# A change to a kernel

A Trainium2 kernel in raw Bass. Each change is traced through the code before it is run; then its result is given, and at the end why.

## The inputs

From the reference program:

~~~python
kernel_name = 'mk_macaron_d1_jaxref_r8_10a83b'
~~~

The reference program's inputs, by name, type and shape:

~~~text
L0_attn_x: float32 [16, 512, 128]
L0_attn_Wq: float32 [128, 128]
L0_attn_bq: float32 [128]
L0_attn_Wk: float32 [128, 128]
L0_attn_bk: float32 [128]
L0_attn_Wv: float32 [128, 128]
L0_attn_bv: float32 [128]
L0_attn_Wo: float32 [128, 128]
L0_attn_bo: float32 [128]
L0_attn_rel_emb: float32 [511, 8]
L0_ffn_ln_gamma: float32 [128]
L0_ffn_ln_beta: float32 [128]
L0_ffn_router_w: float32 [8, 128]
L0_ffn_gate_up_w: float32 [8, 768, 128]
L0_ffn_down_w: float32 [8, 128, 384]
L0_ffn_shared_gate_up_w: float32 [256, 128]
L0_ffn_shared_down_w: float32 [128, 128]
~~~

## The kernel

This version passes the check below. Parts that the changes do not touch are left out, as marked.

~~~python
from contextlib import ExitStack
import numpy as np
import concourse.bass as bass
from concourse import mybir
F32 = mybir.dt.float32
F32R = mybir.dt.float32r
BF16 = mybir.dt.bfloat16
I32 = mybir.dt.int32
U32 = mybir.dt.uint32
ALU = mybir.AluOpType
ACT = mybir.ActivationFunctionType
AX = mybir.AxisListType.X
P = 128
D = 128
B, L = 16, 512
TOK = B * L
NT = TOK // P
JT = L // P
NB = NT // JT
E, FF, SFF = 8, 384, 128
TOPK = 2
FC = FF // P
TR = 2 * P
REG = TOK + TR
ET = (TOPK * TOK) // TR + E - 1
DX = D + 1
NPAD = (TR // P) * E
SPARE = NPAD + (TR // P) * (ET - (TOPK * TOK) // TR)
# ... lines 29 to 31 left out
H, HD = 16, 8
# ... lines 33 to 35 left out
NQ = L // A8
GT = 16
# ... lines 38 to 44 left out
NS = 4
# ... lines 46 to 57 left out
def wait(eng, *pairs):
    pairs = [(s, v) for s, v in pairs if not (isinstance(v, int) and v <= 0)]
    for _, v in pairs:
        if not isinstance(v, int):
            eng.compute_val(v)
    for s, v in pairs:
        eng.wait_ge(s, v)
class Step:
    def __init__(self, lap, r, u=4):
        self.i, self.r, self.u = lap, r, u
    def n(self, off=0):
        return self.i * self.u + (self.r + off)
    def slot(self, off=0, ring=4):
        return (self.r + off) % ring
    def lap(self, off=0, ring=4):
        return self.i * (self.u // ring) + (self.r + off) // ring
    def pairs(self, off):
        return self.i * 2 + ((self.r + off) // 2 + 1)
    def pair(self, off):
        return (self.r + off) // 2 % 2
    def on(self, off, count):
        return not isinstance(self.i, int) or 0 <= self.n(off) < count
def run_steps(eng, first, last, loop_from, loop_to, emit, u=4):
    for s in range(first, loop_from):
# ... lines 82 to 87 left out
class Chain:
    def __init__(self, eng, sem, base=0):
        self.eng, self.sem, self.base, self.k = eng, sem, base, 0
    def __call__(self, ins):
        ins.then_inc(self.sem, 1)
        self.k += 1
    def hold(self, k=None):
        wait(self.eng, (self.sem, self.base + (self.k if k is None else k)))
def flat(ap):
    return ap.rearrange("p a b -> p (a b)")
def build(nc, T):
    with ExitStack() as top:
        def sb(ctx, name, shape, dt=F32):
            return ctx.enter_context(nc.sbuf_tensor(name, shape, dt))
        def ps(ctx, name, shape):
            return ctx.enter_context(nc.psum_tensor(name, shape, F32))
        def dram(name, shape):
            return nc.dram_tensor(name, shape, F32).ap()
        XR = sb(top, "residual", [P, NT, D])
        ident = sb(top, "ident", [P, P])
        mhalf = sb(top, "minus_half", [P, JT])
        eps = sb(top, "eps", [P, JT])
        gam = sb(top, "gamma_col", [P, 1])
        bet = sb(top, "beta_col", [P, 1])
        xd = dram("dispatched", [E * REG + (SPARE - NPAD) * P, DX])
        yd = dram("expert_out", [(TOPK * NT + SPARE) * P, D])
        rec = dram("qkv_record", [B, P, REC])
        otd = dram("attn_out_T", [B, P, L])
# ... lines 116 to 122 stand in the diff
                                ("wv", [P, D], F32), ("bq", [P, 1], F32), ("bk", [P, 1], F32), ("bv", [P, 1], F32),
                                ("relw", [P, RELW], F32), ("mask", [P, A8], F32), ("maskp", [P, A8], F32),
                                ("sel", [P, P], F32)):
            K[name] = sb(top, "c_" + name, shape, dt)
        K["batch0"] = sb(top, "c_batch0", [P, 7 * L])
        K["KT0"] = K["batch0"][:, 0:2 * L].rearrange("p (c n) -> p c n", c=2)
        K["QA0"], K["QB0"] = (K["batch0"][:, k * L:(k + 2) * L].rearrange("p (c a t) -> p c a t", c=2, a=A8) for k in (2, 4))
        K["VT0"] = K["batch0"][:, 6 * L:]
        K["Os"] = [sb(top, f"c_Os{q}", [P, L]) for q in range(4)]
        K["s_os"] = [top.enter_context(nc.semaphore(f"attn_in{q}")) for q in range(4)]
        K["s_in0"] = top.enter_context(nc.semaphore("qkv_in0"))
# ... lines 134 to 136 left out
def ffn(K, tag, last):
    nc, sb = K["nc"], K["sb"]
    with ExitStack() as c:
        R = dict(
            DD=sb(c, tag + "_pdiff", [P, NT]),
            G1=sb(c, tag + "_gate1", [P, NT]),
            G2=sb(c, tag + "_gate2", [P, NT]),
# ... lines 144 to 151 left out
def route(K, tag, R, add_attention):
    nc, T, sb, ps, XR, ident, gam, bet, mhalf, eps, xd, yd = (
        K[k] for k in ("nc", "T", "sb", "ps", "XR", "ident", "gam", "bet", "mhalf", "eps", "xd", "yd"))
    rT, w8, erow, sgT, suT, sdT, tid, lower, tau, trib, onesb, zero, wo, Os = (
        K[k] for k in ("rT", "w8", "erow", "sgT", "suT", "sdT", "tid", "lower", "tau", "trib", "onesb", "zero", "wo", "Os"))
    DD, G1, G2, run, tab, Wh, Wl, Wd = (R[k] for k in ("DD", "G1", "G2", "run", "tab", "Wh", "Wl", "Wd"))
    first = not add_attention
    xtag, tag = tag + "x", tag + "d"
    NS = TR // P
    XR8, YR = 8, 24
    WCH = E * 2 * FF // NB
    NR = 8
    with ExitStack() as c:
        Wf = [sb(c, f"{tag}_Wgu{q}", [P, WCH]) for q in range(2)]
        if first:
# ... lines 167 to 169 left out
        mv = sb(c, tag + "_mv", [P, NT, 2])
        rs = sb(c, tag + "_rs", [P, NT])
# ... lines 172 to 176 left out
        n0 = [[sb(c, f"{tag}_n0{k}{q}", [P, JT, DX]) for q in range(NR)] for k in range(TOPK)]
# ... lines 178 to 183 left out
        idx = sb(c, tag + "_idx", [P, TOPK, NT], U32)
# ... lines 185 to 187 left out
        e2 = sb(c, tag + "_e2", [P, NT])
        sh = sb(c, tag + "_sh", [P, NT])
# ... lines 190 to 192 left out
        to = [sb(c, f"{xtag}_to{q}", [P, NS], U32) for q in range(YR)]
# ... lines 194 to 199 left out
        Xs = [late[:, 2 * TR + q * NS * DX:2 * TR + (q + 1) * NS * DX].rearrange("p (g d) -> p g d", g=NS) for q in range(XR8)]
        xsg, xh = ([act6[:, (2 * k + q) * FC * TR:(2 * k + q + 1) * FC * TR].rearrange("p (c n) -> p c n", c=FC)
                    for q in range(2)] for k in range(2))
        homes = Os + [flat(n0[k][q][:]) for q in range(4) for k in range(TOPK)]
        Ys = [home[:, x * TR:(x + 1) * TR].rearrange("p (g d) -> p g d", g=NS) for home in homes for x in range(2)]
        bank = [ps(c, f"{tag}_bank{q}", [P, L]) for q in range(8)]
        psT, psL, psR, psG, psU = bank[0:2], bank[2], bank[3], bank[4], bank[5]
        psY, psE = (bank[q][:].rearrange("p (j d) -> p j d", j=JT) for q in (6, 7))
        psX, xY = (bank[q][:, 0:TR].rearrange("p (g n) -> p g n", g=NS) for q in (0, 6))
        psGU = [[bank[q][:].rearrange("p (u n) -> p u n", u=2) for q in three] for three in ((1, 2, 3), (7, 4, 5))]
        gate_at, up_at = ((0, 0), (0, 1), (1, 0)), ((2, 0), (2, 1), (1, 1))
        S = Sems(nc, c, tag)
# ... lines 212 to 218 stand in the diff
        if add_attention:
            s_os = K["s_os"]
            s_o, s_oa = S("oproj"), S("oadded")
        else:
            s_xa = [S(f"x_in{q}") for q in range(3)]
            s_late, s_w0 = S("late"), S("w_first")
        SX = Sems(nc, c, xtag)
        s_ld = [SX(f"in{q}") for q in range(4)]
# ... lines 227 to 237 stand in the diff
            row = eng.value_load(row0[0:1, e:e + 1], min_val=0, max_val=E * REG - TR)
            eng.dma_start(xd[bass.ds(row, TR), :], pads[TR * e:TR * e + TR, :]).then_inc(s_x, 16)
        def expert(eng, s, off):
            return eng.value_load(tab[0:1, 0, bass.ds(s.n(off), 1)], min_val=0, max_val=E - 1)
        block = c.enter_context(nc.Block())
        @block.sync
        def _(sp):
            def load_weights(k):
                wait(sp, (s_lo, k - 1))
                sp.dma_start(Wf[k % 2][:], T["WguT"][:, WCH * k:WCH * k + WCH]).then_inc(s_wf[k % 2], 16)
            def load_attention(k):
                wait(sp, (s_o, k - 3))
                sp.dma_start(Os[k % 4][:], K["otd"][k:k + 1, :, :].rearrange("a p n -> (a p) n")).then_inc(s_os[k % 4], 16)
            def load_late():
                for k, t in (("wo", "WoT"), ("bob", "bo"), ("wq", "WqT"), ("wk", "WkT"), ("wv", "WvT"), ("bq", "bq"),
                             ("bk", "bk"), ("bv", "bv"), ("mask", "maska"), ("maskp", "maskp"), ("sel", "sumsel")):
                    sp.dma_start(K[k][:], T[t]).then_inc(s_late, 16)
                for a in range(A8):
                    off = L - 1 - (NQ - 1) - NQ * a
                    for p0 in (a * HD, 64 + a * HD):
                        sp.dma_start(K["relw"][p0:p0 + HD, :], T["relT"][:, off:off + RELW]).then_inc(s_late, 16)
            def load_rows(s):
                q = s.slot()
                row = sp.value_load(tab[0:1, 1, bass.ds(s.n(), 1)], min_val=0, max_val=(E * REG + (SPARE - NPAD) * P) // TR - 1)
                wait(sp, (s_tx, s.n(1 - XR8)), (s_to, s.n(1 - XR8)), (s_ld[q], 16 * s.lap()))
# ... lines 263 to 276 stand in the diff
            sp.dma_start(Wd[:], T["WdT"]).then_inc(s_wd, 16)
            for k in range(2, NB):
                load_weights(k)
                if first and k == NB // 2:
                    load_late()
                if add_attention and k + 2 < NB:
                    load_attention(k + 2)
            sp.wait_ge(s_tab, 2)
            for q in range(4):
                sp.wait_ge(s_sc[q], SC * (2 * EARLY // 4))
            for n in range(XR8):
                load_rows(Step(0, n, XR8))
            sp.dma_start(xd[E * REG:, :], pads[NPAD * P:, :]).then_inc(s_x, 16)
# ... lines 290 to 292 left out
            sp.wait_ge(s_wd, 16)
            if first:
                sp.wait_ge(s_late, 16 * NLATE)
            run_steps(sp, XR8, NA, XR8, NA, load_rows, XR8)
            sp.wait_ge(s_tab, 4)
            sp.wait_ge(s_x, 16 * (E + 1))
            for q in range(4):
                sp.wait_ge(s_sc[q], SC * (NB // 4))
# ... lines 301 to 324 stand in the diff
                for g in range(NS):
                    pool.indirect_dma_start(yd, bass.IndirectOffsetOnAxis(to[y][:, g:g + 1], 0), Ys[y][:, g, :],
                                            None).then_inc(s_st[q], 16)
            for q in range(4):
                pool.wait_ge(s_st[q], 16 * NS * ((ET - q + 3) // 4))
        @block.vector
        def _(dve):
            tt, ts = nc.vector.tensor_tensor, nc.vector.tensor_scalar
            stt = nc.vector.scalar_tensor_tensor
            reduce_max, reduce_sum, copy = nc.vector.reduce_max, nc.vector.reduce_sum, nc.vector.tensor_copy
            w8b = w8[:].unsqueeze(1).broadcast_to([P, JP, E])
            cv = Chain(dve, s_v)
            def bc(col):
                return col.unsqueeze(2).broadcast_to([P, JP, E])
            def residual(s):
# ... lines 340 to 346 stand in the diff
                elif s in (0, 2, 6):
                    dve.wait_ge(s_xa[(0, 2, 6).index(s)], 16)
                wait(dve, (s_A, KA * (s - 1)))
                for j in range(JT):
                    nc.vector.bn_stats(st[s % 2][:, j, :], XR[:, JT * s + j, :]).then_inc(s_A, 1)
            def aggr(s, j):
                wait(dve, (s_A, KA * s + JT))
                nc.vector.bn_aggr(mv[:, JT * s + j, :], st[s % 2][:, j, :]).then_inc(s_A, 1)
            def refine(p, i):
                ch = Chain(dve, s_rs, KR * p + i)
# ... lines 357 to 359 left out
                if i == 0:
                    wait(dve, (s_A, KA * (2 * p + 2)))
                    ch(ts(vf[:], mv[:, JP * p:JP * p + JP, 1], 1.0 + LN_EPS, LN_EPS * LN_EPS, ALU.mult, ALU.add))
                elif i == 1:
                    ch(ts(half[:], vf[:].bitcast(I32), 1, None, ALU.logical_shift_right))
                elif i == 2:
                    ch(ts(guess[:], half[:], -1.0, float(0x5F3759DF), ALU.mult, ALU.add))
                elif i % 3 == 0:
                    ch(stt(out=t2[:], in0=y, scalar=-0.5, in1=y, op0=ALU.mult, op1=ALU.mult))
                elif i % 3 == 1:
                    ch(tt(t2[:], t2[:], vf[:], ALU.mult))
                else:
                    out = yn[:] if i < KR - 1 else rs[:, JP * p:JP * p + JP]
                    ch(stt(out=out, in0=t2[:], scalar=1.5, in1=y, op0=ALU.add, op1=ALU.mult))
            def normalize(s):
                wait(dve, (s_rs, KR * (s // 2 + 1)), (s_sc[s % 4], SC * ((s - NR) // 4 + 1)))
                for j in range(JT):
                    t = JT * s + j
                    ts(n0[0][s % NR][:, j, 0:D], XR[:, t, :], mv[:, t, 0:1], rs[:, t:t + 1], ALU.subtract, ALU.mult
                       ).then_inc(s_C, 1)
            def hidden(s):
                wait(dve, (s_sg, s + 1), (s_dn, s - 1))
                tt(h[s % 2][:], psU[:], sg[s % 2][:], ALU.mult).then_inc(s_h, 1)
            def shared(s):
                wait(dve, (s_dn, s + 1))
                stt(out=residual(s), in0=psY[:], scalar=0.5, in1=residual(s), op0=ALU.mult, op1=ALU.add
                    ).then_inc(s_add, 1)
            def low(s):
                w = slice(WCH * s, WCH * s + WCH)
                wait(dve, (s_hi, s + 1))
                tt(Wl[:, w], Wf[s % 2][:], Wh[:, w].bitcast(F32), ALU.subtract).then_inc(s_lo, 1)
            def pick(ch, out, top, between):
# ... lines 392 to 395 left out
                ch(tt(eq[:], pr[:], bc(top), ALU.is_equal))
# ... lines 397 to 406 left out
            def choose(p, ch):
# ... lines 408 to 412 left out
                wait(dve, (s_ex, p + 1))
# ... lines 414 to 432 left out
            def rows(p):
# ... lines 434 to 436 left out
                wait(dve, (s_rk, p + 1), (s_E, KE * p))
# ... lines 438 to 475 left out
            def full_tiles():
# ... lines 477 to 484 left out
                copy(tab[:, 0, 0:NA], ex).then_inc(s_tab, 1)
                cv.hold()
                cv(tt(row, row, at, ALU.add))
                cv.hold()
                copy(tab[:, 1, 0:NA], row).then_inc(s_tab, 1)
                cv(tt(left[:], incl[:], tf[:], ALU.subtract))
# ... lines 491 to 494 left out
                cv(tt(used[:], used[:], left[:], ALU.subtract))
            def rest(i):
# ... lines 497 to 500 left out
                elif i == 1:
                    cv.hold()
                    cv(tt(left[:], tf[:], used[:], ALU.subtract))
                    cv(copy(jump[:], tf[:]))
                    cv.hold()
                    cv(tt(jump[:, 0:E - 1], tf[:, 0:E - 1], used[:, 1:E], ALU.subtract))
# ... lines 507 to 511 left out
                elif i == 4:
                    cv(ts(far, tau[:, 0:n], float(NA + E * REG // TR - (TOPK * TOK) // TR), None, ALU.add))
# ... lines 514 to 516 left out
                    cv(tt(at, tau[:, 0:n], nb, ALU.subtract))
                    cv(tt(ex, ex, ok, ALU.mult))
                    cv.hold()
                    copy(tab[:, 0, NA:], ex).then_inc(s_tab, 1)
                    cv(stt(out=row, in0=at, scalar=used[0:1, 0:1], in1=row, op0=ALU.add, op1=ALU.add))
                else:
                    cv.hold()
                    cv(tt(row, row, far, ALU.subtract))
                    cv.hold()
                    cv(tt(row, row, ok, ALU.mult))
                    cv.hold()
                    cv(tt(row, row, far, ALU.add))
                    cv.hold()
                    copy(tab[:, 1, NA:], row).then_inc(s_tab, 1)
            def split(s, off):
                q, t = s.slot(off, 2), s.slot(off, YR)
                e = expert(dve, s, off)
                wait(dve, (s_xf, s.n(off + 1)), (x_gu, s.n(off - 1)))
                copy(Xh[q][:], Xf[q]).then_inc(s_hl, 1)
                copy(Th[q][:], Wh[:, bass.ds(e * (2 * FF), 2 * FF)].bitcast(F32)).then_inc(s_hl, 1)
# ... lines 537 to 548 stand in the diff
                if s.on(1, ET):
                    split(s, 1)
                if s.on(0, ET):
                    q = s.slot(0, 2)
                    wait(dve, (x_sg, 2 * s.n() + 1), (x_dn, s.n(-1)))
                    if isinstance(s.i, int) and s.n() == 0:
                        wait(dve, (s_h, NB), (s_dn, NB))
                    tt(xh[q][:, 0:2, :], psGU[q][2], xsg[q][:, 0:2, :], ALU.mult).then_inc(x_h, 1)
                    wait(dve, (x_sg, 2 * s.n(1)))
                    tt(xh[q][:, 2, :], psGU[q][1][:, 1, :], xsg[q][:, 2, :], ALU.mult).then_inc(x_h, 1)
            if first:
                cv(nc.vector.memset(zero[:], 0.0))
# ... lines 561 to 570 left out
            for i in range(KR):
# ... lines 572 to 574 left out
            if first:
                dve.wait_ge(s_w, 16 * NW)
                cv(copy(trib[:], tri[:]))
                cv(copy(onesb[:], ones[:]))
            cv(copy(run[:], erow[:]))
# ... lines 580 to 586 left out
            def best(p, ch):
# ... lines 588 to 591 left out
                ch(tt(z[:], lg, bc(v[:, 0, :]), ALU.subtract))
            ch = Chain(dve, s_D)
# ... lines 594 to 605 left out
            for p in range(1, PAIRS):
                a, b, more = 2 * p, 2 * p + 1, p + 1 < PAIRS
                ch = Chain(dve, s_D, KD * p)
# ... lines 609 to 629 left out
            dve.wait_ge(s_E, KE * PAIRS)
            copy(row0[:], run[0:1, :]).then_inc(s_row, 1)
# ... lines 632 to 642 left out
            dve.wait_ge(s_ex, PAIRS + 1)
            cg(ts(sh[:], e2[:], 1.0, None, ALU.add))
            cg.hold()
            cg(nc.vector.reciprocal(G2[:], sh[:]))
            cg.hold()
            cg(ts(G1[:], G2[:], 0.5, None, ALU.mult))
            cg.hold()
            cg(tt(G2[:], G1[:], e2[:], ALU.mult))
        @block.scalar
        def _(act):
            if first:
                for dst, src in ((ident, "ident"), (gam, "gamma"), (bet, "beta"), (rT, "routerT")):
                    act.dma_start(dst[:], T[src]).then_inc(s_w0, 16)
# ... lines 656 to 661 stand in the diff
                nc.scalar.activation(nT[s % 2][:], psT[s % 2][:], ACT.Identity, bias=bet[:], scale=gam[:]).then_inc(s_nT, 1)
            def high(s):
                act.wait_ge(s_wf[s % 2], 16 * (s // 2 + 1))
                nc.scalar.activation(Wh[:, WCH * s:WCH * s + WCH], Wf[s % 2][:], ACT.Copy).then_inc(s_hi, 1)
# ... lines 666 to 671 stand in the diff
            for p in range(PAIRS):
                a, b, more = 2 * p, 2 * p + 1, p + 1 < PAIRS
                transposed(a)
                transposed(b)
# ... lines 676 to 681 stand in the diff
                    high(b)
                    gate(a)
                    gate(b)
                    high(a + 2)
                    high(b + 2)
                else:
                    gate(a)
# ... lines 689 to 695 left out
            def xf(s, off):
                wait(act, (s_tx, s.n(off + 1)), (s_hl, 3 * s.n(off - 1)))
                nc.scalar.activation(Xf[s.slot(off, 2)], bank[0][:, 0:TR], ACT.Identity, bias=bet[:], scale=gam[:]
                                     ).then_inc(s_xf, 1)
            def weights(s, off):
                e = expert(act, s, off)
                nc.scalar.activation(Tl[s.slot(off, 2)][:], Wl[:, bass.ds(e * (2 * FF), 2 * FF)].bitcast(F32),
                                     ACT.Copy).then_inc(s_wl, 1)
            xf(Step(0, 0, XR8), 0)
            act.wait_ge(s_tab, 2)
            act.wait_ge(s_lo, NB)
            for k in range(2):
                weights(Step(0, k, XR8), 0)
            act.wait_ge(s_gu, NB)
            act.wait_ge(s_h, NB)
            def emit(s):
                if s.on(1, ET):
                    xf(s, 1)
                if s.on(0, ET):
                    q = s.slot(0, 2)
# ... lines 716 to 720 left out
            for n in range(XR8):
                emit(Step(0, n, XR8))
            act.wait_ge(s_tab, 4)
            run_steps(act, XR8, ET, XR8, ET // XR8 * XR8, emit, XR8)
            act.wait_ge(s_D, KD * PAIRS)
            nc.scalar.activation(e2[:], DD[:], ACT.Exp).then_inc(s_ex, 1)
        @block.tensor
        def _(pe):
            def keep_busy(count):
                for _ in range(count):
# ... lines 731 to 737 stand in the diff
                for j in range(JT):
                    t = nc.tensor.transpose(psT[s % 2][:, j * P:(j + 1) * P], n0[0][s % NR][:, j, 0:D], ident[:])
                t.then_inc(s_tp, 1)
            def logits(s):
                wait(pe, (s_nT, s + 1), (s_D, KD * (s // 2 - 1) + 2 if s >= 2 else 0))
                for j in range(JT):
                    at = (s % 2 * JT + j) * E
# ... lines 745 to 747 left out
            def gate_up(s):
                wait(pe, (s_sg, s), (s_h, s))
                nc.tensor.matmul(psG[:], sgT[:], nT[s % 2][:], start=True, stop=True)
                nc.tensor.matmul(psU[:], suT[:], nT[s % 2][:], start=True, stop=True).then_inc(s_gu, 1)
            def down(s):
                wait(pe, (s_h, s + 1), (s_add, s))
                for j in range(JT):
                    t = nc.tensor.matmul(psY[:, j, :], h[s % 2][:, j * P:(j + 1) * P], sdT[:], start=True, stop=True)
                t.then_inc(s_dn, 1)
            def ranks(p):
                mk = M[p % 2]
                if p == 0 and first:
                    pe.wait_ge(s_v, 3)
                wait(pe, (s_D, KD * (p + 1)), (s_E, KE * p))
                nc.tensor.matmul(psR[:, 0:JP * E], trib[:], flat(mk[:]), start=True, stop=False, skip_group_check=True)
                for j in range(JP):
                    r = nc.tensor.matmul(psR[:, (j + 1) * E:(JP + 1) * E], onesb[:],
                                         mk[:, j:j + 1, :].broadcast_to([P, JP - j, E]), start=False,
# ... lines 766 to 774 stand in the diff
                wait(pe, (s_ld[q], 16 * (s.lap(off) + 1)), (s_xf, s.n(off)))
                if isinstance(s.i, int) and s.n(off) == 0:
                    pe.wait_ge(s_nT, NB)
# ... lines 778 to 793 stand in the diff
                transposes(b)
                logits(a)
                logits(b)
                if p > 0:
                    down(a - 1)
                    if more:
                        oproj(b + 2)
                if first and p == 0:
# ... lines 802 to 808 stand in the diff
                    gate_up(b)
                else:
                    wait(pe, (s_D, KD * p + 2))
                    keep_busy(10 if first else 4)
                    gate_up(b)
                    ranks(p)
                if p == PAIRS - 1:
                    tx(Step(0, 0, XR8), 0)
                down(a)
                if more and a + 4 < NB:
                    oproj(a + 4)
                keep_busy(6 if first else 2)
            down(NB - 1)
            pe.wait_ge(s_tab, 2)
            wait(pe, (s_lo, NB), (s_wd, 16), (s_wl, 1))
            wait(pe, (s_nT, NB), (s_D, KD * PAIRS), (s_E, KE * PAIRS))
            def emit(s):
                if s.on(1, ET):
                    tx(s, 1)
                if s.on(0, ET):
                    q = s.slot(0, 2)
                    if isinstance(s.i, int) and s.n() == 1:
                        wait(pe, (s_sg, NB), (s_h, NB))
                        if add_attention:
                            pe.wait_ge(s_oa, NB)
# ... lines 834 to 842 left out
                if s.on(-1, ET):
                    q = s.slot(-1, 2)
# ... lines 845 to 848 left out
                    for k in range(FC):
                        w = Wd[:, bass.ds(e * FC + k, 1), :].rearrange("p o n -> p (o n)")
# ... lines 851 to 855 left out
            for n in range(XR8):
                emit(Step(0, n, XR8))
            pe.wait_ge(s_tab, 4)
            run_steps(pe, XR8, ET + 1, XR8, ET // XR8 * XR8, emit, XR8)
def load_batch(sp, K, b, tiles, sem, which):
# ... lines 861 to 866 left out
    for k in which:
        if k < 2:
            sp.dma_start(KT[64 * k:64 * k + 64, :, :], halves(L)).then_inc(sem, 16)
        elif k == 2:
            sp.dma_start(qa[0:64], halves(0)).then_inc(sem, 16)
        elif k == 3:
            sp.dma_start(qa[64:128, :, 0:L - 1], halves(0)[:, :, 1:L]).then_inc(sem, 16)
        elif k < 4 + 2 * A8:
# ... lines 875 to 877 left out
            if k % 2 == 0:
                sp.dma_start(qb[64 + p0:64 + p0 + HD], src).then_inc(sem, 16)
            else:
                sp.dma_start(qb[p0:p0 + HD, :, 0:NQ - 1], src[:, :, 1:NQ]).then_inc(sem, 16)
        else:
            sp.dma_start(VT[:], rec[b, :, 2 * L:3 * L]).then_inc(sem, 16)
def combine(K, tag, R, last):
    nc, T, sb, ps, XR, ident, mhalf, eps, yd, rec = (
        K[k] for k in ("nc", "T", "sb", "ps", "XR", "ident", "mhalf", "eps", "yd", "rec"))
    G1, G2 = R["G1"], R["G2"]
    tag = tag + "c"
    with ExitStack() as c:
        Y = [sb(c, f"{tag}_Y{q}", [P, TOPK, JT, D]) for q in range(4)]
        S = Sems(nc, c, tag)
        s_cb = S("combined")
        s_ga = [S(f"loaded{q}") for q in range(4)]
        s_st = [S(f"stored{q}") for q in range(4)]
        KC, KA = 2 * JT, 2 * JT
        if not last:
            s_A, s_rs, s_C, s_tp, s_xT, s_mm, s_f, s_r, s_bk = (
                S(x) for x in ("stats", "rstd", "normed", "transp", "xT", "qkv", "qkvf", "rec", "scaled"))
# ... lines 899 to 904 left out
            sh = [sb(c, f"{tag}_sh{q}", [P, JT]) for q in range(4)]
            KN = 4
            rs = [sb(c, f"{tag}_rs{q}", [P, JT]) for q in range(4)]
            xn = [sb(c, f"{tag}_xn{q}", [P, JT, D]) for q in range(2)]
            xT = sb(c, tag + "_xT", [P, L])
            Vf = [sb(c, f"{tag}_Vf{q}", [P, L]) for q in range(2)]
            rc = [sb(c, f"{tag}_rec{q}", [P, REC]) for q in range(4)]
            psT = ps(c, tag + "_psT", [P, L])
            psQ = [ps(c, f"{tag}_psQ{q}", [P, L]) for q in range(3)]
            psB, zero = ps(c, tag + "_psB", [P, L]), K["zero"]
        isq = float(1.0 / np.sqrt(HD))
# ... lines 916 to 927 stand in the diff
                if s.on(2, NB):
# ... lines 929 to 936 stand in the diff
                    sp.dma_start(rec[bass.ds(b, 1), :, :].rearrange("a p n -> (a p) n"), rc[q][:]
                                 ).then_inc(s_st[q], 16)
            run_steps(sp, 0, NB - 4, 4, NB - 4, emit)
            for n in range(NB - 4, NB + 3):
                emit(Step(n // 4, n % 4))
                if not last and n < NB:
                    if n == NB - 4:
                        sp.wait_ge(s_st[0], 16)
                    load_batch(sp, K, 0, (K["KT0"], K["QA0"], K["QB0"], K["VT0"]), K["s_in0"], range(n % 4, 21, 4))
            for q in range(4):
                sp.wait_ge(s_st[q], 16 * (NB // 4))
        @block.gpsimd
        def _(pool):
            if last:
                return
            def emit(s):
                if s.on(-1, NB):
                    q = s.slot(-1)
                    wait(pool, (s_A, KA * s.n()), (s_rs, KN * s.n(-1)))
                    nc.gpsimd.tensor_tensor(ve[:], mv[q][:, :, 1], eps[:], ALU.add).then_inc(s_rs, 1)
                    nc.gpsimd.tensor_scalar(nm[:], mv[q][:, :, 0], -1.0, None, ALU.mult).then_inc(s_rs, 1)
                    wait(pool, (s_rs, KN * s.n(-1) + 2), (s_C, JT * s.n(-4)))
                    nc.gpsimd.tensor_tensor(rs[q][:], ve[:], mhalf[:], ALU.pow).then_inc(s_rs, 1)
                    wait(pool, (s_rs, KN * s.n(-1) + 3))
                    nc.gpsimd.tensor_tensor(sh[q][:], nm[:], rs[q][:], ALU.mult).then_inc(s_rs, 1)
            run_steps(pool, 0, NB + 1, 4, NB, emit)
        @block.vector
        def _(dve):
            def emit(s):
                if s.on(-1, NB):
                    q = s.slot(-1)
                    wait(dve, (s_ga[q], 16 * TOPK * (s.lap(-1) + 1)))
                    for k, gate in ((0, G1), (1, G2)):
                        for j in range(JT):
                            t = JT * s.n(-1) + j
                            x = XR[:, bass.ds(t, 1), :].rearrange("p o d -> p (o d)")
                            nc.vector.scalar_tensor_tensor(out=x, in0=Y[q][:, k, j, :], scalar=gate[:, bass.ds(t, 1)],
                                                           in1=x, op0=ALU.mult, op1=ALU.add).then_inc(s_cb, 1)
                        wait(dve, (s_cb, KC * s.n(-1) + JT * (k + 1)))
                if last:
                    return
                if s.on(-1, NB):
                    wait(dve, (s_A, KA * s.n(-1)))
                if s.on(-1, NB):
                    for j in range(JT):
                        nc.vector.bn_stats(st[:, j, :], flat(XR[:, bass.ds(JT * s.n(-1) + j, 1), :])).then_inc(s_A, 1)
                    wait(dve, (s_A, KA * s.n(-1) + JT))
                if s.on(-1, NB):
                    for j in range(JT):
                        nc.vector.bn_aggr(mv[s.slot(-1)][:, j, :], st[:, j, :]).then_inc(s_A, 1)
                if s.on(-3, NB):
                    q, q2 = s.slot(-3), s.slot(-3, 2)
                    wait(dve, (s_f, 3 * s.n(-2)), (s_st[q], 16 * s.lap(-3)))
# ... lines 990 to 996 left out
            return
        @block.scalar
        def _(act):
            nc.scalar.activation(bks[:], bk[:], ACT.Copy, scale=isq).then_inc(s_bk, 1)
            act.wait_ge(s_bk, 1)
            def emit(s):
# ... lines 1003 to 1009 stand in the diff
                    for j in range(JT):
                        nc.scalar.activation(xn[s.slot(-1, 2)][:, j, :], flat(XR[:, bass.ds(JT * s.n(-1) + j, 1), :]),
                                             ACT.Identity, bias=sh[q][:, j:j + 1], scale=rs[q][:, j:j + 1]).then_inc(s_C, 1)
                if s.on(-2, NB):
                    q = s.slot(-2)
                    wait(act, (s_r, s.n(-3)), (s_st[q], 16 * s.lap(-2)))
                    r = rc[q]
                    for n, (dst, bias, scale) in enumerate(((r[:, 0:L], bq, 1.0), (r[:, L:2 * L], bks, isq),
                                                            (Vf[q2][:], bv, 1.0))):
                        wait(act, (s_mm, 3 * s.n(-2) + n + 1))
                        nc.scalar.activation(dst, psQ[n][:], ACT.Identity, bias=bias[:], scale=scale
# ... lines 1021 to 1023 left out
        def _(pe):
            def keep_busy(count):
                for _ in range(count):
                    nc.tensor.matmul(psB[:, 0:L - P], zero[:, 0:P], zero[:], start=True, stop=True, skip_group_check=True)
            def emit(s):
                if s.on(-2, NB):
                    wait(pe, (s_C, JT * s.n(-1)), (s_xT, s.n(-2)))
                    for j in range(JT):
                        m = nc.tensor.transpose(psT[:, j * P:(j + 1) * P], xn[s.slot(-2, 2)][:, j, :], ident[:])
                    m.then_inc(s_tp, 1)
                    wait(pe, (s_xT, s.n(-1)), (s_f, 3 * s.n(-2)))
                    for n, w in enumerate((wq, wk, wv)):
                        nc.tensor.matmul(psQ[n][:], w[:], xT[:], start=True, stop=True).then_inc(s_mm, 1)
            keep_busy(36)
            run_steps(pe, 0, NB + 2, 4, NB, emit)
            keep_busy(24)
def attention(K):
    nc, T, sb, ps, rec, otd = (K[k] for k in ("nc", "T", "sb", "ps", "rec", "otd"))
    with ExitStack() as c:
        R, mask, maskp, sel, bob, XR, zero = (K[k] for k in ("relw", "mask", "maskp", "sel", "bob", "XR", "zero"))
# ... lines 1044 to 1061 left out
        S = Sems(nc, c, "att")
        (s_ex, s_qk, s_sc, s_mx, s_p, s_tr, s_wz, s_we, s_pv, s_rr, s_x, s_ri, s_o) = (
            S(x) for x in ("expanded", "qk", "scores", "max", "probs", "transposed", "wzero",
                           "wexp", "pv", "recip", "spread", "out_copied", "out"))
# ... lines 1066 to 1070 left out
        def _(sp):
# ... lines 1072 to 1076 left out
            for b in range(1, B + 1):
# ... lines 1078 to 1081 left out
                if b == B - 4:
                    for k in range(4):
                        sp.dma_start(K["Os"][k][:], otd[k]).then_inc(K["s_os"][k], 16)
                if b + 2 < B:
                    sp.wait_ge(s_sc, b * NQ)
                    sp.wait_ge(s_ex, b * NQ)
# ... lines 1088 to 1090 left out
        def _(pool):
# ... lines 1092 to 1110 left out
            for b in range(B):
                q = b % RING
                pool.wait_ge(s_in[q], NIN * (b // RING + 1))
                for t in range(0, NQ, 2):
                    u = (b * NQ + t) // 2
                    if u >= NS:
                        pool.wait_ge(s_sc, 2 * (u - NS) + 2)
                    qk = QA[q][:, :, :, t].unsqueeze(2).broadcast_to([P, 2, A8, A8])
                    nc.gpsimd.tensor_tensor(SK[u % NS][:], qk, mk, ALU.mult).then_inc(s_ex, 1)
                    qr = QB[q][:, :, :, t].unsqueeze(3).broadcast_to([P, 2, A8, A8])
                    nc.gpsimd.tensor_tensor(SR[u % NS][:], qr, mr, ALU.mult).then_inc(s_ex, 1)
                    G = (b * NQ + t) // GT - 1
# ... lines 1123 to 1133 left out
        def _(pe):
# ... lines 1135 to 1153 left out
            def keep_busy(count):
                for _ in range(count):
                    nc.tensor.matmul(psS[(B * NQ // 2 - 3) % NPAIR][:, 0, 0:L - P], zero[:, 0:P], zero[:], start=True, stop=True,
                                     skip_group_check=True)
            def keys_part(n, h):
                b, q = n // NQ, n // NQ % RING
                if h == 0:
                    if n % NQ == 0:
                        pe.wait_ge(s_in[q], NIN * (b // RING + 1))
                    if n % 2 == 0:
                        pe.wait_ge(s_ex, n + 2)
# ... lines 1165 to 1171 left out
            def rel_part(n, h):
# ... lines 1173 to 1179 left out
                if h == 1:
                    m.then_inc(s_sc, 1)
# ... lines 1182 to 1203 left out
        def _(dve):
            def transpose(U):
                G, pair = U // (GT // 2), U % (GT // 2)
                dve.wait_ge(s_p, 2 * U + 2)
                if pair == 0:
                    wait(dve, (s_pv, G - 1))
                nc.vector.transpose(PT[G % 2][:, :, 2 * pair:2 * pair + 2, :, :].rearrange("p r i h a -> p r (i h a)"),
                                    Pr[U % NPAIR][:].rearrange("p i (r x) -> p r i x", x=32)).then_inc(s_tr, 1)
            for U in range(B * NQ // 2):
                for n in (2 * U, 2 * U + 1):
                    dve.wait_ge(s_sc, n + 1)
# ... lines 1215 to 1221 left out
        def _(act):
            def spread_out(G):
                wait(act, (s_o, G))
                act.wait_ge(s_pv, G + 1)
                nc.scalar.activation(ri[:], psV[G % 2][:], ACT.Copy).then_inc(s_ri, 1)
            for w in W:
                for hh in range(4):
                    nc.scalar.activation(w[:, hh, :, :, :].rearrange("p r k d -> p (r k) d"),
                                         zero[:, 0:HD].unsqueeze(1).broadcast_to([P, KEYS32 * 4, HD]), ACT.Copy).then_inc(s_wz, 1)
            for n in range(B * NQ):
                b, U, G, tt = n // NQ, n // 2, n // GT, n % GT
# ... lines 1233 to 1236 left out
                if tt == 0:
                    wait(act, (s_rr, G - 1))
                nc.scalar.activation(Pr[s][:, n % 2, :], psS[s][:, n % 2, :], ACT.Exp, bias=nmx[s][:, n % 2:n % 2 + 1],
                                     accum_out=rs[:, G % 2, tt:tt + 1]).then_inc(s_p, 1)
                if tt == 2 * NORM - 2 and G >= 2:
                    spread_out(G - 2)
                k = n % NQ
                if 0 <= k < 4:
# ... lines 1245 to 1250 left out
                    nc.scalar.activation(W[b % 2][p, :, :, k, :], src, ACT.Copy).then_inc(s_we, 1)
            spread_out(B * NG - 2)
            spread_out(B * NG - 1)
_F = np.float32
def kernel(**inputs):
    import concourse.bacc as _bacc
    from concourse.bass_utils import run_bass_kernel_spmd as _run
    a = {k[3:]: np.asarray(v) for k, v in inputs.items()}
# ... lines 1259 to 1261 left out
    rel = np.concatenate([rel[MAXLEN - 1:], rel, np.repeat(rel[-1:], L - 1 - (MAXLEN - 1), axis=0)])
    arrays = {
        "x": a["attn_x"].reshape(TOK, D),
        "ident": np.eye(P, dtype=_F),
        "w8": np.broadcast_to(np.arange(E, 0, -1, dtype=_F), (P, E)),
        "maska": np.concatenate([np.kron(np.eye(A8, dtype=_F), np.ones((HD, 1), _F))] * 2),
        "maskp": np.tile(np.eye(A8, dtype=_F), (H, 1)),
        "sumsel": np.einsum("kK,hH,ad->khaHKd", np.eye(4, dtype=_F), np.eye(4, dtype=_F), np.ones((A8, HD), _F)).reshape(P, P),
        "gamma": a["ffn_ln_gamma"].reshape(D, 1),
        "beta": a["ffn_ln_beta"].reshape(D, 1),
        "routerT": a["ffn_router_w"].T,
# ... lines 1273 to 1281 stand in the diff
        "WguT": gu.reshape(E * 2 * FF, D).T,
        "WdT": dn.transpose(0, 2, 1).reshape(E * FC, P, D).transpose(1, 0, 2),
        "WqT": a["attn_Wq"].T, "WkT": a["attn_Wk"].T, "WvT": a["attn_Wv"].T,
        "bq": a["attn_bq"].reshape(D, 1), "bk": a["attn_bk"].reshape(D, 1), "bv": a["attn_bv"].reshape(D, 1),
        "WoT": a["attn_Wo"].T.reshape(4, 4, HD, D).transpose(1, 0, 2, 3).reshape(D, D),
        "bo": np.broadcast_to(a["attn_bo"], (P, D)),
        "relT": rel.T,
    }
    arrays = {f"in_{k}": np.ascontiguousarray(v) for k, v in arrays.items()}
    nc = _bacc.Bacc("TRN2", target_bir_lowering=False, num_devices=1)
    T = {k[3:]: nc.dram_tensor(k, v.shape, U32 if v.dtype == np.uint32 else F32, kind="ExternalInput").ap()
         for k, v in arrays.items()}
    T["out"] = nc.dram_tensor("out", (TOK, D), F32, kind="ExternalOutput").ap()
    build(nc, T)
    r = _run(nc, [arrays], core_ids=[0])
    return r.results[0]["out"].reshape(B, L, D)
~~~

## The check

Each version is built for the chip and then run in the instruction-level simulator with its race detector on. The run must end, and the outputs must be finite and agree with the reference within bounds. A version can fail by a data race, a semaphore race, a deadlock, NaN or inf, wrong values, a read of memory that it has not written, or a refusal by the build. The simulator fills memory that was never written with NaN and refuses most reads of bytes that still belong to an earlier tile.

## Change 1, to the kernel above

~~~diff
--- before.py
+++ after.py
@@ -116,7 +116,7 @@
         K = dict(nc=nc, T=T, sb=sb, ps=ps, XR=XR, ident=ident, mhalf=mhalf, eps=eps, gam=gam, bet=bet, xd=xd, yd=yd,
                  rec=rec, otd=otd)
         for name, shape, dt in (("rT", [P, E], F32), ("w8", [P, E], F32), ("erow", [P, E], F32), ("sgT", [P, SFF], F32),
-                                ("suT", [P, SFF], F32), ("sdT", [P, D], F32), ("tid", [P, TOPK, NT], U32),
+                                ("suT", [P, SFF], F32), ("sdT", [P, D], F32), ("tid", [P, TOPK, NT], F32),
                                 ("lower", [P, E, E], F32), ("tau", [1, ET], F32),
                                 ("trib", [P, P], BF16), ("onesb", [P, P], BF16), ("zero", [P, L - P], BF16),
                                 ("wo", [P, D], F32), ("bob", [P, D], F32), ("wq", [P, D], F32), ("wk", [P, D], F32),
@@ -212,7 +212,7 @@
         s_w, s_A, s_rs, s_C, s_tp, s_nT, s_lg, s_D, s_ex, s_rk, s_E, s_gu, s_sg, s_h, s_dn, s_add, s_hi, s_lo = (
             S(x) for x in ("w", "stats", "rstd", "normed", "transp", "nT", "logits", "route", "exp", "rank",
                            "rows", "gateup", "silu", "hidden", "down", "added", "whi", "wlo"))
-        s_nb, s_id, s_wd = S("copied"), S("dest"), S("wd")
+        s_nb, s_wd = S("copied"), S("wd")
         s_v, s_row, s_x, s_tab, s_G = (S(x) for x in ("map", "padrow", "padded", "tiletab", "gates"))
         s_wf = [S(f"wf{q}") for q in range(2)]
         s_sc = [S(f"scattered{q}") for q in range(4)]
@@ -227,11 +227,11 @@
         s_st = [SX(f"out{q}") for q in range(4)]
         s_tx, s_xf, s_hl, x_gu, x_sg, x_h, x_dn, s_y, s_wl, s_to = (
             SX(x) for x in ("tx", "xf", "hilo", "gateup", "silu", "hidden", "down", "y", "wlo", "dest"))
-        KA, KC, KD, KE, KR = 8, JT, 18, 8, 12
+        KA, KC, KD, KE, KR, KB = 8, JT, 18, 8, 12, 1 + TOPK
         NW0, NW, NLATE = 4, 10, 11 + 2 * A8
         SC = 16 * TOPK * JT
         PAIRS = NB // 2
-        pads = T["pads"].bitcast(F32)
+        pads = T["pads"]
         def tokens(k):
             return slice(JT * k, JT * k + JT)
         def pad(eng, e):
@@ -263,14 +263,13 @@
                 sp.dma_start(Xs[s.slot(0, XR8)], xd[bass.ds(row * TR, TR), :].rearrange("(g p) d -> p g d", p=P)
                              ).then_inc(s_ld[q], 16)
             if first:
-                xv = T["x"].rearrange("(s p j) d -> p s (j d)", p=P, j=JT)
-                xr = XR[:].rearrange("p (s j) d -> p s (j d)", j=JT)
-                sp.dma_start(xr[:, 0:2, :], xv[:, 0:2, :]).then_inc(s_xa[0], 16)
+                xv = T["x"].rearrange("(n p) d -> p n d", p=P)
+                sp.dma_start(XR[:, 0:8, :], xv[:, 0:8, :]).then_inc(s_xa[0], 16)
                 for k in range(2):
                     load_weights(k)
-                sp.dma_start(xr[:, 2:6, :], xv[:, 2:6, :]).then_inc(s_xa[1], 16)
+                sp.dma_start(XR[:, 8:24, :], xv[:, 8:24, :]).then_inc(s_xa[1], 16)
                 sp.wait_ge(s_w, 16 * NW)
-                sp.dma_start(xr[:, 6:16, :], xv[:, 6:16, :]).then_inc(s_xa[2], 16)
+                sp.dma_start(XR[:, 24:64, :], xv[:, 24:64, :]).then_inc(s_xa[2], 16)
             else:
                 for k in range(2):
                     load_weights(k)
@@ -301,24 +300,15 @@
             run_steps(sp, NA, ET, NA, ET // XR8 * XR8, load_rows, XR8)
         @block.gpsimd
         def _(pool):
-            if first:
-                pool.wait_ge(s_w, 16 * NW)
             for p in range(PAIRS):
-                steps = (2 * p, 2 * p + 1)
-                for s in steps:
-                    wait(pool, (s_sc[s % 4], SC * (s // 4)))
-                    for k in range(TOPK):
-                        nc.gpsimd.tensor_copy(n0[k][s % NR][:, :, D].bitcast(U32), tid[:, k, tokens(s)]).then_inc(s_id, 1)
                 wait(pool, (s_E, KE * (p + 1)))
-                for s in steps:
-                    wait(pool, (s_nb, s + 1), (s_id, TOPK * (s + 1)))
+                for s in (2 * p, 2 * p + 1):
+                    wait(pool, (s_nb, KB * (s + 1)))
                     for j in range(JT):
                         for k in range(TOPK):
                             t = JT * s + j
                             pool.indirect_dma_start(xd, bass.IndirectOffsetOnAxis(idx[:, k, t:t + 1], 0),
                                                     n0[k][s % NR][:, j, :], None).then_inc(s_sc[s % 4], 16)
-            for q in range(4):
-                pool.wait_ge(s_sc[q], SC * (NB // 4))
             for n in range(ET):
                 q, y = n % 4, n % YR
                 wait(pool, (s_to, n + 1), (s_y, n + 1), (s_st[q], 16 * NS * (n // 4)))
@@ -340,7 +330,7 @@
                 return XR[:, tokens(s), :]
             def add_attn(s):
                 wait(dve, (s_o, s + 1))
-                tt(residual(s), residual(s), psE[:], ALU.add).then_inc(s_oa, 1)
+                tt(residual(s), residual(s), (psE if s else psY)[:], ALU.add).then_inc(s_oa, 1)
             def stats(s):
                 if add_attention:
                     wait(dve, (s_oa, s + 1))
@@ -537,12 +527,12 @@
                 wait(dve, (s_hl, 3 * s.n(off) + 1))
                 tt(Xl[q][:], Xf[q], Xh[q][:].bitcast(F32), ALU.subtract).then_inc(s_hl, 1)
                 wait(dve, (s_ld[s.slot(off)], 16 * (s.lap(off) + 1)), (s_st[s.slot(off)], 16 * NS * s.lap(off + 4 - YR)))
-                copy(to[t][:], Xs[s.slot(off, XR8)][:, :, D].bitcast(U32)).then_inc(s_to, 1)
+                copy(to[t][:], Xs[s.slot(off, XR8)][:, :, D]).then_inc(s_to, 1)
             def tile(s):
                 if s.on(-2, ET):
                     wait(dve, (x_dn, s.n(-1)), (s_st[s.slot(-2)], 16 * NS * s.lap(2 - YR)))
                     if isinstance(s.i, int) and s.n(-2) == 8:
-                        wait(dve, (s_sc[0], 3 * SC), (s_sc[1], 3 * SC), (s_nb, NB), (s_tp, NB))
+                        wait(dve, (s_sc[0], 3 * SC), (s_sc[1], 3 * SC), (s_nb, KB * NB), (s_tp, NB))
                     if isinstance(s.i, int) and s.n(-2) == 16:
                         wait(dve, (s_sc[2], 3 * SC), (s_sc[3], 3 * SC))
                     copy(Ys[s.slot(-2, YR)], xY).then_inc(s_y, 1)
@@ -656,6 +646,8 @@
                 for dst, src in ((w8, "w8"), (tri, "tri"), (ones, "ones"), (erow, "erow"), (tid, "tid"),
                                  (sgT, "shG"), (suT, "shU"), (sdT, "shD"), (lower, "lower"), (tau, "tau")):
                     act.dma_start(dst[:], T[src]).then_inc(s_w, 16)
+                act.wait_ge(s_v, 1)
+                nc.scalar.activation(sh[:, 0:1], zero[:, 0:1], ACT.Identity)
                 act.wait_ge(s_w0, 16 * NW0)
             def transposed(s):
                 wait(act, (s_tp, s + 1), (s_gu, s - 1))
@@ -666,6 +658,8 @@
             def copy_rows(s):
                 act.wait_ge(s_C, KC * (s + 1))
                 nc.scalar.activation(n0[1][s % NR][:, :, 0:D], n0[0][s % NR][:, :, 0:D], ACT.Copy).then_inc(s_nb, 1)
+                for k in range(TOPK):
+                    nc.scalar.activation(n0[k][s % NR][:, :, D], tid[:, k, tokens(s)], ACT.Copy).then_inc(s_nb, 1)
             def gate(s):
                 wait(act, (s_gu, s + 1), (s_h, s - 1))
                 nc.scalar.activation(sg[s % 2][:], psG[:], ACT.Silu).then_inc(s_sg, 1)
@@ -676,6 +670,8 @@
                 act.wait_ge(s_D, KD * p + 2)
                 nc.scalar.activation(ez[:], z[:], ACT.Exp).then_inc(s_ex, 1)
                 if p == 0:
+                    if first:
+                        act.wait_ge(s_w, 16 * NW)
                     copy_rows(a)
                     copy_rows(b)
                     high(a)
@@ -731,7 +727,7 @@
                     nc.tensor.matmul(psL[:, P:L], zero[:, 0:P], zero[:], start=True, stop=True, skip_group_check=True)
             if first:
                 pe.wait_ge(s_v, 1)
-                keep_busy(16)
+                keep_busy(22)
                 pe.wait_ge(s_w0, 16 * NW0)
             def transposes(s):
                 wait(pe, (s_C, KC * (s + 1)), (s_nT, s - 1))
@@ -766,9 +762,9 @@
                                          stop=j == JP - 1, skip_group_check=True)
                 r.then_inc(s_rk, 1)
             def oproj(s):
-                wait(pe, (s_os[s % 4], 16 * (s // 4 + 1)), (s_oa, s))
+                wait(pe, (s_os[s % 4], 16 * (s // 4 + 1)), (s_oa, s if s > 1 else 0))
                 for j in range(JT):
-                    t = nc.tensor.matmul(psE[:, j, :], Os[s % 4][:].rearrange("p (q j) -> p j q", j=JT)[:, j, :], wo[:], start=True, stop=True)
+                    t = nc.tensor.matmul((psE if s else psY)[:, j, :], Os[s % 4][:, j * P:(j + 1) * P], wo[:], start=True, stop=True)
                 t.then_inc(s_o, 1)
             def tx(s, off):
                 q = s.slot(off)
@@ -778,16 +774,14 @@
                 for g in range(NS):
                     m = nc.tensor.transpose(psX[:, g, :], Xs[s.slot(off, XR8)][:, g, 0:D], ident[:])
                 m.then_inc(s_tx, 1)
-            def wait_busy(p):
-                wait(pe, (s_D, KD * p + 2))
-                keep_busy(8)
-                wait(pe, (s_ex, p + 1))
-                keep_busy(8)
-                wait(pe, (s_D, KD * p + 10))
-                keep_busy(8)
             if add_attention:
-                for s in range(3):
+                for s in range(2):
                     oproj(s)
+                keep_busy(4)
+                oproj(2)
+            for sem, count in ((s_A, JT), (s_A, 2 * JT), (s_A, 4 * JT), (s_rs, 4), (s_rs, 8), (s_rs, 12)):
+                pe.wait_ge(sem, count)
+                keep_busy(3)
             for p in range(PAIRS):
                 a, b, more = 2 * p, 2 * p + 1, add_attention and p + 1 < PAIRS
                 transposes(a)
@@ -802,7 +796,6 @@
                     pe.wait_ge(s_w, 16 * NW)
                 gate_up(a)
                 if p == 0:
-                    wait_busy(p)
                     ranks(p)
                     if more:
                         oproj(b + 2)
@@ -916,12 +909,12 @@
         block = c.enter_context(nc.Block())
         @block.sync
         def _(sp):
-            yv = yd[0:TOPK * TOK, :].rearrange("(k s p j) d -> p k s (j d)", k=TOPK, p=P, j=JT)
+            yv = yd[0:TOPK * TOK, :].rearrange("(k n p) d -> p k n d", k=TOPK, p=P)
             def load(s, off):
                 q = s.slot(off)
                 wait(sp, (s_cb, KC * s.n(off - 3)))
                 for k in range(TOPK):
-                    sp.dma_start(Y[q][:, k, :, :].rearrange("p j d -> p (j d)"), yv[:, k, bass.ds(s.n(off), 1), :].rearrange("p o x -> p (o x)")).then_inc(s_ga[q], 16)
+                    sp.dma_start(Y[q][:, k, :, :], yv[:, k, bass.ds(JT * s.n(off), JT), :]).then_inc(s_ga[q], 16)
             for k in range(2):
                 load(Step(0, k), 0)
             def emit(s):
@@ -929,8 +922,8 @@
                     load(s, 2)
                 if last and s.on(-1, NB):
                     wait(sp, (s_cb, KC * s.n()))
-                    ov = T["out"].rearrange("(s p j) d -> p s (j d)", p=P, j=JT)[:, bass.ds(s.n(-1), 1), :].rearrange("p o x -> p (o x)")
-                    sp.dma_start(ov, XR[:, bass.ds(JT * s.n(-1), JT), :].rearrange("p j d -> p (j d)")).then_inc(s_st[s.slot(-1)], 16)
+                    ov = T["out"].rearrange("(n p) d -> p n d", p=P)[:, bass.ds(JT * s.n(-1), JT), :]
+                    sp.dma_start(ov, XR[:, bass.ds(JT * s.n(-1), JT), :]).then_inc(s_st[s.slot(-1)], 16)
                 if not last and s.on(-3, NB):
                     q, b = s.slot(-3), s.n(-3)
                     wait(sp, (s_f, 3 * s.n(-2)), (s_r, s.n(-2)))
@@ -1003,7 +996,7 @@
                 if s.on(-2, NB):
                     q2 = s.slot(-2, 2)
                     wait(act, (s_tp, s.n(-1)), (s_mm, 3 * s.n(-2)))
-                    nc.scalar.activation(xT[:].rearrange("p (q j) -> p j q", j=JT), psT[:].rearrange("p (j q) -> p j q", j=JT), ACT.Copy).then_inc(s_xT, 1)
+                    nc.scalar.activation(xT[:], psT[:], ACT.Copy).then_inc(s_xT, 1)
                 if s.on(-1, NB):
                     q = s.slot(-1)
                     wait(act, (s_rs, KN * s.n()), (s_tp, s.n(-2)))
@@ -1273,9 +1266,9 @@
         "erow": np.broadcast_to(np.arange(E, dtype=_F) * _F(REG), (P, E)),
         "tri": np.triu(np.ones((P, P), _F), 1),
         "ones": np.ones((P, P), _F),
-        "tid": np.arange(TOPK * TOK, dtype=np.uint32).reshape(TOPK, NB, P, JT).transpose(2, 0, 1, 3).reshape(P, TOPK, NT),
-        "pads": np.concatenate([np.zeros((SPARE * P, D), np.uint32),
-                                TOPK * TOK + np.arange(SPARE * P, dtype=np.uint32)[:, None]], axis=1),
+        "tid": np.arange(TOPK * TOK, dtype=_F).reshape(TOPK, NT, P).transpose(2, 0, 1),
+        "pads": np.concatenate([np.zeros((SPARE * P, D), _F),
+                                np.arange(TOPK * TOK, (TOPK * NT + SPARE) * P, dtype=_F)[:, None]], axis=1),
         "lower": np.broadcast_to(np.tril(np.ones((E, E), _F)), (P, E, E)),
         "tau": np.arange(ET, dtype=_F).reshape(1, ET),
         "shG": sgu[:SFF].T, "shU": sgu[SFF:].T, "shD": sdn.T,
~~~

### Trace

1. The hunks, in order.
 - `tid` changes from U32 to F32.
 - `s_id` is deleted.
 - `KB = 1 + TOPK = 3` is added, and `pads` loses its bitcast.
 - The `x` load uses `(n p)` token order into `XR`, on semaphores `s_xa[0..2]`.
 - The Pool block loses its `tid` copies, `wait(pool, (s_sc[s % 4], SC * (s // 4)))` and the final `s_sc` waits. It now waits on `s_nb` at `KB * (s + 1)`.
 - `add_attn(0)` reads `psY`.
 - `to` is copied by value. The tile 8 wait uses `KB * NB`.
 - ACT gains a warm-up into `sh[:, 0:1]`.
 - `copy_rows` gains two copies into column `D` of `n0`, and a `s_w` wait precedes the first `copy_rows`.
 - PE filler counts change, `oproj` uses `psY` for s = 0, `wait_busy` is removed and six staged waits are added.
 - `yv`, `ov`, `xT`, host `tid` and `pads` move to `(n p)` order and floats.

2. Is the float id exact from end to end? `tid` holds 0..16383, and `pads` holds 16384 up to `(TOPK * NT + SPARE) * P`, which is exactly `SPARE * P` values. fp32 holds these exactly. ACT Copy stores fp32 and the scatter moves bytes. `copy(to[t][:], Xs[...][:, :, D])` converts fp32 to U32 on DVE, below 2^24. The host dtype selection makes both DRAM tensors F32. This closes.

3. Does the token order agree everywhere? Tile n, partition p is now token n*128+p: the load uses `(n p) d`, and `tid` is `reshape(TOPK, NT, P).transpose(2, 0, 1)`. `yv` is `(k n p)`, with y row k*8192 + n*128 + p. `ov` is the same. `xT` copies `psT` straight, so column j*128+p is the token inside the batch. `oproj` takes `Os[...][:, j * P:(j + 1) * P]`, again tile j. The `x` loads cover tiles 0:8, 8:24 and 24:64, which are s 0-1, 2-5 and 6-15, matching `elif s in (0, 2, 6)`. This closes.

4. Is the ACT warm-up legal? `zero` is written by the first `cv(nc.vector.memset(zero[:], 0.0))`, which raises `s_v` to 1, and ACT waits for 1. `sh` is written again by DVE only after `dve.wait_ge(s_ex, PAIRS + 1)`, and that increment comes from a later ACT instruction on a strict FIFO. This closes.

5. Can `oproj` collide or deadlock? PE runs `oproj(0)` into bank 6 and `oproj(1)` into bank 7 without an `s_oa` wait. `oproj(2)` writes bank 7 after `s_oa >= 2`, so both earlier reads have finished. `down(0)` writes bank 6 later in PE order. The filler goes to `psL`, bank 2, where no logits are live yet. The adds need only `s_o` 1 and 2, already issued. This closes.

6. Are the staged PE waits reachable? KA = 8, so stats and aggr of s = 0,1 give `s_A` 16 = 4*JT. `refine` for p = 0 gives `s_rs` 12 = KR. `transposes(0)` needs `s_C`, which needs `s_rs` at 12 anyway. No new cycle is formed. Dropping `wait_busy` leaves `ranks` with its own `(s_D, KD * (p + 1))`.

7. Do the new column writes have an owner before the scatter? `copy_rows(s)` makes three `s_nb` increments, giving 3*(s+1), and Pool waits for `KB * (s + 1)`. The `tid` load is covered by `act.wait_ge(s_w, 16 * NW)` in the first route, and the tile is retained for the second. DVE's `KB * NB` = 48 is the final count. Slot reuse at s = 8 is guarded only through `s_C`, whose `normalize(8)` waits on `s_sc[0]`. That wait is therefore the one to test.

8. What does `s_sc[0]` now count? SC = 16*2*4 = 128. The scatters of s = 0, 4, 8, 12 all increment `s_sc[0]`.
 - Before the change, Pool waited for 128 at s = 4, for 256 at s = 8 and for 384 at s = 12, so each group had landed before the next group on that semaphore was issued.
 - After it, the s = 4 path on Pool is `wait(pool, (s_E, KE * (p + 1)))` with p = 2 and `wait(pool, (s_nb, KB * (s + 1)))` = 15. Neither says anything about the completion of the s = 0 scatters.

9. Does some other engine order s = 0 completion before s = 4 issue? The printed `s_sc` waits are these. `normalize(s)` waits for `SC * ((s - NR) // 4 + 1)`, which at s = 4 is SC*0 and is dropped by `wait`. The sync waits come after `s_tab` 2, and the DVE tile waits come later still. So `s_nb` and `s_E` for s = 4 can be reached with the s = 0 scatters still in flight.

10. Which wait can be met by the wrong increments? `normalize(8)` waits for `s_sc[0] >= 128` before overwriting `n0[0][0]`. In flight can be eight DMAs of s = 0 and eight of s = 4, 256 increments in all. For example, 112 from s = 0 and 16 from s = 4 reach 128 while one s = 0 DMA still reads slot 0. The Trainium skill's DMA page states that completion is not ordered between DMAs and that two in flight on one semaphore can fill each other's count.

11. Could `normalize(8)` always run before s = 4 is issued? The placement of the `rows(2)` and `normalize(8)` calls is left out. If `normalize(8)` came before `rows(2)` raised `s_E` to 24, that one wait would be safe. Printed neighbours make this unlikely: `ranks(p)` needs `s_E` at `KE * p`, and PE reaches `transposes(8)` only after `ranks(3)`, so the engines work within about one pair of each other. Nothing printed orders it in any case.

12. The same fault has later sites. DVE at tile 8 waits for `(s_sc[0], 3 * SC)` = 384 and at tile 16 for `s_sc[2]` = 384. The s = 12 and 14 groups are no longer held for 384, so those counts can be completed by the fourth group while the third still reads the `n0` slots that `Ys` overwrites. `sp.wait_ge(s_sc[q], SC * (2 * EARLY // 4))` is also a partial count; `EARLY` is left out. The full waits at `SC * (NB // 4)` remain sound.

13. Does the removed final Pool wait matter by itself? Expert scatters read `Ys` behind `s_y`, and sync holds the full `s_sc` count before the remaining loads. It adds no separate fault.

14. Weighing: layout, dtype, bank 6 and the PE waits all close. What remains is the removed per-semaphore hold before a semaphore is reused, first met at `normalize(8)` or at its sisters. The wait itself is ambiguous before any byte is overwritten, so a semaphore race is forecast ahead of the data race on `n0`. The doubt is whether the detector treats scatters on one Pool queue as ordered.

Verdict before the run: it fails with a semaphore race (chance of passing: 27 in 100).

### Result

The version failed with a semaphore race.

~~~text
SemaphoreRace: DVE (I-2554) waits for semaphore $132 f1d_scattered0 >= 128, which can be met by Pool (I-974) (incremented it to 16), Pool (I-977) (incremented it to 32), Pool (I-980) (incremented it to 48), Pool (I-983) (incremented it to 64), Pool (I-986) (incremented it to 80), Pool (I-989) (incremented it to 96), Pool (I-992) (incremented it to 112), Pool (I-995) (incremented it to 128) and also by Pool (I-1076) (incremented it to 144), Pool (I-1079) (incremented it to 160), Pool (I-1082) (incremented it to 176), Pool (I-1085) (incremented it to 192), Pool (I-1088) (incremented it to 208), Pool (I-1091) (incremented it to 224), Pool (I-1094) (incremented it to 240), Pool (I-1097) (incremented it to 256): on hardware the wait may pass after either.
~~~

## Trying a fix

Steps 8 to 10 found it: DVE (I-2554) is `normalize(8)` waiting for `f1d_scattered0 >= 128`; Pool I-974 to I-995 are the scatters of s = 0, I-1076 to I-1097 those of s = 4. Pool must again hold each group for its predecessor, curing step 12's sites too.

~~~diff
--- before.py
+++ after.py
@@ -304,5 +304,5 @@
                 wait(pool, (s_E, KE * (p + 1)))
                 for s in (2 * p, 2 * p + 1):
-                    wait(pool, (s_nb, KB * (s + 1)))
+                    wait(pool, (s_nb, KB * (s + 1)), (s_sc[s % 4], SC * (s // 4)))
                     for j in range(JT):
                         for k in range(TOPK):
~~~

Each group of eight scatters is now issued only after all earlier groups on its semaphore have landed, so 128, 256 and 384 each name one set of increments, for `normalize`, the tile 8 and 16 waits and the sync wait alike. No cycle arises, since the held-for scatters are already issued. The remaining risk is a second fault hidden in the left-out calls around the staged PE waits or the bank swap, which traced clean. Chance of passing: 85 in 100.

The patched version passed the check.

The pass confirms that the fault named in the message is gone, and that no further one stops the run; the patched version was not run on a chip. The line cures the fault by restoring only the hold, while the rest of the change stays. It gives up overlap between a group and the group four steps later. The forecast's remark on the sync wait rests on `EARLY`, which is left out. Step 12's sites were not tested apart.

## Why change 1 failed

An increment that a wait for at least a count did not count is safe when it is ordered after the wait, or after the increments that the wait counted. Before the change, Pool's hold gave the second order by waiting for each earlier group on the semaphore. It stood among the `tid` copies and went with them.

On a chip the fault can do harm. The Trainium skill's DMA page reports stale data on trn2 from two DMAs in flight on one semaphore. Here `normalize(8)` could overwrite `n0[0][0]` while a step 0 scatter still reads it, sending wrong rows to `xd` (not run).

The trace in hindsight. The forecast was right, and steps 8 to 10 decided it. Step 11 rested on the left-out placement of the `rows` and `normalize` calls; the message settles that nothing orders the scatters of s = 4 after that wait. Step 14's doubt is settled as well: the detector does not take the completions of scatters on one Pool queue as ordered. Step 12's later sites, `3 * SC` = 384 at tiles 8 and 16, are not named in the message, so the failing run does not test them. By the code the patched version closes them, since its Pool waits for 384 before the scatters of each s from 12 to 15. The value of `EARLY` stays unprinted.

To carry over. When a block that prepares data is removed from a DMA-issuing queue, check whether its waits also kept successive DMA groups on a shared semaphore apart; a consumer waiting for a partial count needs the later group ordered after the earlier group's landing or after the wait itself.
